# A change to a kernel

A Trainium2 kernel in raw Bass. Each change is traced through the code before it is run; then its result is given, and at the end why.

## The inputs

From the reference program:

~~~python
kernel_name = 'mk_gnn_ffn_d4_gnn_r32_e10b88'
~~~

The reference program's inputs, by name, type and shape:

~~~text
x: float32 [3125, 256]
src: int32 [53125]
dst: int32 [53125]
edge_attr_8: float32 [53125, 8]
edge_weight: float32 [53125]
L0_gnn_W: float32 [4, 256, 64]
L0_gnn_a_src: float32 [4, 64, 1]
L0_gnn_a_dst: float32 [4, 64, 1]
L0_ffn_router_w: float32 [8, 256]
L0_ffn_w1: float32 [8, 256, 256]
L0_ffn_b1: float32 [8, 256]
L0_ffn_w2: float32 [8, 256, 256]
L0_ffn_b2: float32 [8, 256]
L1_gnn_W_rel: float32 [256, 256]
L1_gnn_b_rel: float32 [256]
L1_gnn_W_root: float32 [256, 256]
L1_gnn_gamma: float32 [256]
L1_gnn_beta: float32 [256]
L1_ffn_W1: float32 [256, 1024]
L1_ffn_b1: float32 [1024]
L1_ffn_Wg: float32 [1024, 8]
L1_ffn_bg: float32 [8]
L1_ffn_Wd: float32 [8, 1024, 256]
L1_ffn_bd: float32 [8, 256]
L2_gnn_W1: float32 [256, 256]
L2_gnn_as1: float32 [256]
L2_gnn_ad1: float32 [256]
L2_gnn_b1: float32 [256]
L2_gnn_W2: float32 [256, 256]
L2_gnn_as2: float32 [256]
L2_gnn_ad2: float32 [256]
L2_gnn_b2: float32 [256]
L2_gnn_W3: float32 [256, 256]
L2_gnn_as3: float32 [256]
L2_gnn_ad3: float32 [256]
L2_gnn_b3: float32 [256]
L2_ffn_Wr: float32 [256, 8]
L2_ffn_br: float32 [8]
L2_ffn_ln_g: float32 [8, 256]
L2_ffn_ln_b: float32 [8, 256]
L2_ffn_W1: float32 [8, 256, 1024]
L2_ffn_b1: float32 [8, 1024]
L2_ffn_W2: float32 [8, 1024, 256]
L2_ffn_b2: float32 [8, 256]
L3_gnn_c1_w1: float32 [256, 256]
L3_gnn_c1_b1: float32 [256]
L3_gnn_c1_w2: float32 [256, 256]
L3_gnn_c1_b2: float32 [256]
L3_gnn_c1_g: float32 [256]
L3_gnn_c1_b: float32 [256]
L3_gnn_bn1_g: float32 [256]
L3_gnn_bn1_b: float32 [256]
L3_gnn_c2_w1: float32 [256, 256]
L3_gnn_c2_b1: float32 [256]
L3_gnn_c2_w2: float32 [256, 256]
L3_gnn_c2_b2: float32 [256]
L3_gnn_c2_g: float32 [256]
L3_gnn_c2_b: float32 [256]
L3_gnn_bn2_g: float32 [256]
L3_gnn_bn2_b: float32 [256]
L3_ffn_Wr: float32 [256, 8]
L3_ffn_br: float32 [8]
L3_ffn_W1: float32 [8, 256, 512]
L3_ffn_b1: float32 [8, 512]
L3_ffn_W2: float32 [8, 512, 256]
L3_ffn_b2: float32 [8, 256]
L3_ffn_gamma: float32 [256]
L3_ffn_beta: float32 [256]
~~~

## The kernel

This version passes the check below. Parts that the changes do not touch are left out, as marked.

~~~python
from contextlib import ExitStack
import concourse.bass as bass
from concourse import mybir
F32 = mybir.dt.float32
BF16 = mybir.dt.bfloat16
I32 = mybir.dt.int32
I16 = mybir.dt.int16
U16 = mybir.dt.uint16
ALU = mybir.AluOpType
ACT = mybir.ActivationFunctionType
AX_X = mybir.AxisListType.X
RMAX = bass.bass_isa.ReduceOp.max
N, E, C = 3125, 53125, 256
P = 125
T = N // P
CH = E // P
KH = C // 128
GT = 5
# ... lines 19 to 21 left out
SPAN_T = 2
SPANS_N = -(-T // SPAN_T)
R_CH = CH // T
ROUNDS = CH // R_CH
WIN = 160
assert ROUNDS * R_CH == CH
U = 18
UC = 3
PAD = max(U, R_CH)
BIG = 1.0e30
# ... lines 32 to 34 left out
NX = 8
HEADS = 4
HO = C // HEADS
LN_EPS = 1e-5
class Phase:
    count = 0
# ... lines 41 to 49 left out
    def __exit__(self, *args):
        done = self.stack.__exit__(*args)
# ... lines 52 to 54 left out
    def sb(self, name, shape, dt=F32):
        return self.stack.enter_context(self.nc.sbuf_tensor(self.tag + name, shape, dt))
    def psum(self, name, shape, dt=F32):
        return self.stack.enter_context(self.nc.psum_tensor(self.tag + name, shape, dt))
    def sem(self, name):
        self.sems.append(self.nc.alloc_semaphore(self.tag + name))
        return self.sems[-1]
    def block(self):
        return self.stack.enter_context(self.nc.Block())
class Steps:
    def __init__(self, eng, sem, base=0):
        self.eng, self.sem, self.base, self.n = eng, sem, base, 0
    def __call__(self, ins):
        self.n += 1
        ins.then_inc(self.sem, 1)
        self.eng.wait_ge(self.sem, self.base + self.n)
# ... lines 71 to 76 left out
class Graph:
    def __init__(self, nc, stack):
        def sb(name, shape, dt=F32):
            return stack.enter_context(nc.sbuf_tensor(name, shape, dt))
        self.src = sb("src_col", [P, CH + PAD], I32)
        self.dst = sb("dst_col", [P, CH + PAD], I32)
        self.dstf = sb("dst_value", [P, CH + PAD])
        self.weight = sb("edge_weight_col", [P, CH + PAD])
        self.iota = sb("node_number", [P, N + WIN], I16)
# ... lines 86 to 90 left out
    def rounds_of(self, eng, j, spans=True):
        own = self.range[0:1, int(spans)]
        most = -(-CH // (U if spans else UC))
        rounds = eng.value_load(own[:, 1, tile(j)], min_val=1, max_val=most)
        before = eng.value_load(own[:, 2, tile(j)], min_val=0, max_val=most * T)
# ... lines 96 to 102 left out
        count = eng.value_load(self.windows[0:1, 1, tile(r)], min_val=1, max_val=most)
        before = eng.value_load(self.windows[0:1, 2, tile(r)], min_val=0, max_val=most * ROUNDS)
        return first, count, before
def window_at(nc, first, w):
    at = nc.s_assert_within(first + w * WIN, 0, N - 1, skip_runtime_bounds_check_because="a round's last window starts at or before its last destination")
# ... lines 108 to 110 left out
def load_graph(nc, g, src, dst, weight, x, X):
    with Phase(nc) as ph:
# ... lines 113 to 121 left out
        scratch = ph.sb("scratch", [T, CH])
# ... lines 123 to 131 left out
        made = ph.sem("made")
        counted = ph.sem("counted")
        step = ph.sem("step")
# ... lines 135 to 138 left out
        block = ph.block()
        @block.sync
        def _(sp):
            sp.wait_ge(cleared, 4)
            sp.dma_start(g.dst[:, 0:CH], dst).then_inc(loaded, 16)
            sp.dma_start(g.src[:, 0:CH], src).then_inc(loaded, 16)
            sp.dma_start(g.weight[:, 0:CH], weight).then_inc(loaded, 16)
            sp.dma_start(X[:], rows(x)).then_inc(x_loaded, 16)
            sp.wait_ge(x_loaded, 16)
        @block.gpsimd
        def _(pool):
            pool.memset(g.ident[:], 0.0).then_inc(made, 1)
            pool.wait_ge(made, 1)
            pool.affine_select(out=g.ident[:], in_=g.ident[:], compare_op=ALU.not_equal, fill=1.0, base=0,
                               pattern=[[-1, 128]], channel_multiplier=1).then_inc(made, 1)
# ... lines 154 to 160 left out
        def _(pe):
            pe.wait_ge(made, 2)
            pe.wait_ge(reached, 1)
            for h in range(2):
                last = pe.transpose(turned[:, h, 0:T], reach[:, h:h + 1], g.ident[0:T, 0:T])
            last.then_inc(reach_turned, 1)
        @block.vector
        def _(dve):
# ... lines 169 to 211 left out
            for m, (n, u) in enumerate(((T, UC), (SPANS_N, U))):
                own = g.range[0:1, m]
# ... lines 214 to 242 left out
    then(dve.scalar_tensor_tensor(out=var[:], in0=diff[:], scalar=0.25, in1=var[:], op0=ALU.mult, op1=ALU.add))
# ... lines 244 to 248 left out
def normalize(nc, g, X, XT, XN=None, unit_rows=False, twice=False, table=None):
    with Phase(nc) as ph:
# ... lines 251 to 262 left out
        step = ph.sem("step")
# ... lines 264 to 268 left out
        kept = ph.sem("kept")
        stored = ph.sem("stored")
        block = ph.block()
        if table is not None:
            @block.sync
            def _(sp):
                with sp.Fori(0, NG) as i:
                    sp.wait_ge(slot_kept, (i + 2) * GT)
                    sp.dma_start(table[bass.ds(i * GN, GN), :].rearrange("(t p) c -> p t c", p=P),
                                 XN[:, bass.ds(i * GT, GT), :]).then_inc(stored, 16)
                sp.wait_ge(stored, 16 * NG)
        @block.vector
        def _(dve):
# ... lines 282 to 288 left out
            if unit_rows:
                then(dve.tensor_tensor(b[:], rstd[:], rstd[:], ALU.mult))
                then(dve.tensor_tensor(b[:], b[:], var[:], ALU.mult))
                dve.tensor_scalar(b[:], b[:], float(C), None, ALU.mult).then_inc(var_ready, 1)
# ... lines 293 to 305 left out
            with dve.Fori(0, NG) as i:
                for k in range(GT):
# ... lines 308 to 311 left out
                    dve.tensor_scalar(slot[:, k], X[:, tile(t), :].rearrange("p a c -> p (a c)"), mean[:, tile(t)], rstd[:, tile(t)],
                                      ALU.subtract, ALU.mult).then_inc(slot_ready, 1)
        @block.scalar
        def _(act):
            act.sem_inc(slot_kept, GT)
            act.sem_inc(kept, GT)
# ... lines 318 to 322 left out
            with act.Fori(0, NG) as i:
                for k in range(GT):
# ... lines 325 to 329 left out
                    act.activation(XT[:, :, nodes(i * GT + k)],
                                   turned[:, k, 0:KH * P].rearrange("p (h n) -> p h n", h=KH), ACT.Copy).then_inc(kept, 1)
        @block.tensor
        def _(pe):
            pe.sem_inc(slot_turned, GT)
            with pe.Fori(0, NG) as i:
                for k in range(GT):
                    pe.wait_ge(slot_ready, i * GT + k + 1)
                    pe.wait_ge(kept, i * GT + k + 1)
                    for h in range(KH):
# ... lines 340 to 346 stand in the diff
    with Phase(nc) as ph:
        w = ph.sb("w", [128, KH, full])
        vec = ph.sb("vec", [128, max(len(fold), 1), width])
        prod = ph.sb("prod", [128, width])
        b_row = ph.sb("b_row", [1, width])
        slot = ph.sb("slot", [128, GT, KH, P])
        acc = ph.psum("acc", [P, GT, 512])
        loaded = ph.sem("loaded")
        folded = ph.sem("folded")
        slot_ready = ph.sem("slot_ready")
        multiplied = ph.sem("multiplied")
        kept = ph.sem("kept")
# ... lines 359 to 361 left out
        block = ph.block()
        @block.sync
        def _(sp):
            sp.dma_start(w[:, :, 0:width], weight.rearrange("(h p) n -> p h n", p=128)).then_inc(loaded, 16)
            if bias is not None:
                sp.dma_start(b_row[:], bias).then_inc(loaded, 16)
            for n, (_, v) in enumerate(fold):
                sp.dma_start(vec[:, n], v.partition_broadcast(128)).then_inc(loaded, 16)
            if table:
                with sp.Fori(0, NG) as i:
                    sp.wait_ge(kept, (i + 2) * GT)
                    for dram, lo, n in table:
                        sp.dma_start(dram[bass.ds(i * GN, GN), :].rearrange("(t p) c -> p t c", p=P),
                                     out[:, bass.ds(i * GT, GT), lo:lo + n]).then_inc(stored, 16)
                sp.wait_ge(stored, 16 * NG * len(table))
        @block.vector
        def _(dve):
            dve.wait_ge(loaded, 16 * n_loads)
            then = Steps(dve, folded)
            at = width
            for n, (heads, _) in enumerate(fold):
                for h in range(KH):
                    then(dve.tensor_tensor(prod[:], w[:, h, 0:width], vec[:, n], ALU.mult))
                    then(dve.tensor_reduce(w[:, h, at:at + heads], prod[:].rearrange("p (a c) -> p a c", a=heads), AX_X, ALU.add))
                at += heads
            with dve.Fori(0, NG) as i:
# ... lines 388 to 393 stand in the diff
            pe.wait_ge(loaded, 16 * n_loads)
            if n_folds:
                pe.wait_ge(folded, n_folds)
            with pe.Fori(0, NG) as i:
                for k in range(GT):
                    pe.wait_ge(slot_ready, i * GT + k + 1)
                    pe.wait_ge(kept, i * GT + k + 1)
                    for h in range(KH):
                        last = pe.matmul(acc[:, k, 0:full], slot[:, k, h], w[:, h], start=(h == 0),
                                         stop=(h == KH - 1 and bias is None))
# ... lines 404 to 407 left out
        def _(act):
            act.sem_inc(kept, GT)
            with act.Fori(0, NG) as i:
                for k in range(GT):
                    act.wait_ge(multiplied, (i + 1) * GT + k + 1)
                    act.activation(out[:, tile(i * GT + k), :].rearrange("p a c -> p (a c)"), acc[:, k, 0:full],
                                   ACT.Relu if relu else ACT.Copy).then_inc(kept, 1)
def supply_indices(nc, g, eng, index, index_ready, free, copy):
    def span(j):
        first, rounds, before = g.chunks_of(eng, j)
        with eng.Fori(0, rounds) as i:
            c = chunk_at(nc, first, i)
            for k in range(U):
                eng.wait_ge(free[k], before + i)
                copy(index[:, k:k + 1], g.src[:, bass.ds(c + k, 1)]).then_inc(index_ready, 1)
    with eng.Fori(0, SPANS_N) as j:
        span(j)
def gather_messages(g, pool, table, message, message_ready, index, index_ready):
    total = pool.value_load(g.range[0:1, 1, 2, SPANS_N:SPANS_N + 1], min_val=SPANS_N, max_val=-(-CH // U) * SPANS_N)
    with pool.Fori(0, total) as i:
        for k in range(U):
            pool.wait_ge(index_ready, i * U + k + 1)
            pool.nop(nofuse=True)
            pool.indirect_dma_start(message[:, k, :], None, table,
                                    bass.IndirectOffsetOnAxis(ap=index[:, k:k + 1], axis=0)).then_inc(message_ready[k], 16)
def aggregate(nc, g, table, AT):
    with Phase(nc) as ph:
        index = ph.sb("index", [P, R_CH], I32)
        message = ph.sb("message", [P, R_CH, C])
        spread = ph.sb("spread", [P, R_CH, WIN])
        acc = ph.psum("acc", [128, KH, 512])
        index_ready = ph.sem("index_ready")
# ... lines 440 to 443 left out
        block = ph.block()
        @block.scalar
        def _(act):
            with act.Fori(0, ROUNDS) as r:
                before = g.windows_of(act, r)[2]
                for k in range(R_CH):
                    act.wait_ge(used[k], before)
                    act.copy(index[:, k:k + 1], g.src[:, bass.ds(r * R_CH + k, 1)]).then_inc(index_ready, 1)
        @block.gpsimd
        def _(pool):
            with pool.Fori(0, ROUNDS) as r:
                for k in range(R_CH):
                    pool.wait_ge(index_ready, r * R_CH + k + 1)
                    pool.nop(nofuse=True)
                    pool.indirect_dma_start(message[:, k, :], None, table,
                                            bass.IndirectOffsetOnAxis(ap=index[:, k:k + 1], axis=0)).then_inc(message_ready[k], 16)
        @block.vector
        def _(dve):
            dve.memset(AT[:], 0.0).then_inc(added, 1)
            with dve.Fori(0, ROUNDS) as r:
                first, count, before = g.windows_of(dve, r)
                with dve.Fori(0, count) as w:
                    window = window_at(nc, first, w)
                    for k in range(R_CH):
                        dve.wait_ge(used[k], before + w)
                        dve.tensor_scalar(spread[:, k], g.iota[:, window], g.dstf[:, bass.ds(r * R_CH + k, 1)],
                                          g.weight[:, bass.ds(r * R_CH + k, 1)], ALU.is_equal, ALU.mult).then_inc(spread_ready, 1)
# ... lines 471 to 475 left out
        def _(pe):
            with pe.Fori(0, ROUNDS) as r:
                first, count, before = g.windows_of(pe, r)
                with pe.Fori(0, count) as w:
                    pe.wait_ge(added, before + w + 1)
                    for k in range(R_CH):
                        pe.wait_ge(spread_ready, (before + w) * R_CH + k + 1)
                        pe.wait_ge(message_ready[k], r * 16 + 16)
                        for h in range(KH):
                            last = pe.matmul(acc[:, h, 0:WIN], message[:, k, h * 128:(h + 1) * 128], spread[:, k],
                                             start=(k == 0), stop=(k == R_CH - 1))
# ... lines 487 to 501 stand in the diff
        zero16 = ph.sb("zero16", [P, P], BF16)
        total = ph.sb("total", [P, N], U16)
# ... lines 504 to 517 stand in the diff
        tile_done = ph.sem("tile_done")
        tile_kept = ph.sem("tile_kept")
        looped = ph.sem("looped")
# ... lines 521 to 538 stand in the diff
            dve.tensor_copy(ident16[:], g.ident[0:P, 0:P]).then_inc(setup, 1)
            dve.memset(zero16[:], 0.0).then_inc(setup, 1)
# ... lines 541 to 552 stand in the diff
                    c = chunk_at(nc, first, i, UC)
                    for k in range(UC):
                        dve.wait_ge(used[k], before + i)
                        dve.tensor_scalar(to[:, k], g.iota[:, nodes(j)], g.dstf[:, bass.ds(c + k, 1)], None,
# ... lines 557 to 579 stand in the diff
            with pe.Fori(0, T) as j:
                rounds, before = g.rounds_of(pe, j, spans=False)
                pe.wait_ge(tile_kept, j)
                for b, (lo, hi) in enumerate(SPANS):
                    pe.matmul(acc[:, b, 0:hi - lo], zero16[:], finite(g, lo, hi), start=True, stop=False)
                pe.nop(nofuse=True)
                with pe.Fori(0, rounds) as i:
                    for k in range(UC):
                        pe.wait_ge(ready, (before + i) * (2 * UC) + 2 * k + 2)
                        for b, (lo, hi) in enumerate(SPANS):
                            last = pe.matmul(acc[:, b, 0:hi - lo], to[:, k], from_[:, k, lo:hi], start=False, stop=False)
                        last.then_inc(used[k], 1)
                for b, (lo, hi) in enumerate(SPANS):
                    last = pe.matmul(acc[:, b, 0:hi - lo], zero16[:], finite(g, lo, hi), start=False, stop=True)
                last.then_inc(tile_done, 1)
        @block.scalar
        def _(act):
            with act.Fori(0, T) as j:
                act.wait_ge(tile_done, j + 1)
                act.wait_ge(stored, j * 16)
# ... lines 600 to 607 stand in the diff
                for matrix in expert_rows:
                    sp.dma_start(matrix[bass.ds(v * UN, UN), :].rearrange("(a p) c -> p a c", p=P),
                                 g.zeros[:, 0:C].unsqueeze(1).to_broadcast([P, UT, C])).then_inc(zeroed, 16)
            with sp.Fori(0, T) as j:
                sp.wait_ge(looped, j + 1)
                sp.dma_start(counts[nodes(j), :], total[:]).then_inc(stored, 16)
            sp.wait_ge(zeroed, 32 * (UNITS_MOST + 1))
            sp.wait_ge(stored, 16 * T)
def attend_edges(nc, g, table, prob, X):
    W = C + HEADS
    LAST_SPAN = SPANS_N - 1
    assert LAST_SPAN % 2 == 0
    with Phase(nc) as ph:
        index = ph.sb("index", [P, U], I32)
# ... lines 622 to 626 left out
        acc = ph.psum("acc", [P, 2 * SPAN_T, 512])
        index_ready = ph.sem("index_ready")
# ... lines 629 to 633 left out
        step = ph.sem("step")
        acc_free = ph.sem("acc_free")
        block = ph.block()
        LAST = 3 + SPAN_T
        @block.gpsimd
        def _(pool):
            gather_messages(g, pool, table, message, message_ready, index, index_ready)
        @block.scalar
        def _(act):
            supply_indices(nc, g, act, index, index_ready, message_used, act.copy)
        @block.vector
        def _(dve):
            def feed(j):
                first, rounds, before = g.chunks_of(dve, j)
                with dve.Fori(0, rounds) as i:
                    c = chunk_at(nc, first, i)
                    for k in range(U):
                        dve.wait_ge(used[k], before + i)
                        dve.tensor_scalar(spread[:, k], g.iota[:, nodes(j * SPAN_T, SPAN_T)], g.dstf[:, bass.ds(c + k, 1)], None,
                                          ALU.is_equal).then_inc(spread_ready, 1)
                        dve.tensor_copy(scaled[:, k, C:W], prob[:, bass.ds(c + k, 1), :].rearrange("p a h -> p (a h)")).then_inc(spread_ready, 1)
# ... lines 655 to 702 left out
def softmax_steps(dve, then, act_ready, act_done, count, logits, prob, peak, total, n_rows):
    full = [logits.shape[0], n_rows, logits.shape[-1]]
# ... lines 705 to 710 left out
def first_largest(dve, then, values, order, pick, key, peak, n_rows):
    full = [values.shape[0], n_rows, values.shape[-1]]
# ... lines 713 to 717 left out
def route(nc, g, logits, picks, weight, guard=None):
    K = len(picks)
    with Phase(nc) as ph:
        order_i = ph.sb("order_i", [P, T, NX], I32)
        order = ph.sb("order", [P, T, NX])
        prob = ph.sb("prob", [P, T, NX])
# ... lines 724 to 726 left out
        counted = ph.sem("counted")
        step = ph.sem("step")
        shifted = ph.sem("shifted")
        raised = ph.sem("raised")
        block = ph.block()
        @block.gpsimd
        def _(pool):
            pool.iota(order_i[:], pattern=[[0, T], [-1, NX]], base=NX, channel_multiplier=0).then_inc(counted, 1)
        @block.scalar
        def _(act):
            act.wait_ge(shifted, 1)
            act.activation(prob[:], prob[:], ACT.Exp).then_inc(raised, 1)
# ... lines 739 to 759 left out
def place(nc, g, picks, slot, plan):
    K = len(picks)
    MORE = N // UN
    with Phase(nc) as ph:
# ... lines 764 to 773 left out
        acc = ph.psum("acc", [P, 2, 512])
        made = ph.sem("made")
        picked = ph.sem("picked")
        counted = ph.sem("counted")
        step = ph.sem("step")
        block = ph.block()
        @block.gpsimd
        def _(pool):
            pool.memset(earlier[:], 1.0).then_inc(made, 1)
            pool.wait_ge(made, 1)
            pool.affine_select(out=earlier[:], in_=earlier[:], compare_op=ALU.is_gt, fill=0.0, base=0,
                               pattern=[[1, P]], channel_multiplier=-1).then_inc(made, 1)
            pool.iota(edge_i[:], pattern=[[UN, MORE]], base=UN, channel_multiplier=0).then_inc(made, 1)
        @block.tensor
        def _(pe):
            pe.wait_ge(made, 3)
            pe.wait_ge(picked, 1)
            pe.matmul(acc[:, 0, 0:T * NX], earlier[:], both[:].rearrange("p t e -> p (t e)"), start=True, stop=True)
            pe.matmul(acc[:, 1, 0:T * NX], g.ones[0:P, :], both[:].rearrange("p t e -> p (t e)"), start=True, stop=True).then_inc(counted, 1)
# ... lines 793 to 831 left out
def deal_rows(nc, XN, slot, K, dealt):
    with Phase(nc) as ph:
        index = ph.sb("index", [P, GT, K], I32)
        sent = ph.sb("sent", [P, GT, C])
        index_ready = ph.sem("index_ready")
        sent_ready = ph.sem("sent_ready")
        stored = [ph.sem(f"stored{k}") for k in range(GT)]
        block = ph.block()
        @block.vector
        def _(dve):
            with dve.Fori(0, NG) as i:
                for t in range(GT):
                    dve.wait_ge(stored[t], i * (16 * K))
                    dve.tensor_copy(index[:, t], slot[:, tile(i * GT + t), 0:K].rearrange("p a k -> p (a k)")).then_inc(index_ready, 1)
        @block.scalar
        def _(act):
            with act.Fori(0, NG) as i:
                for t in range(GT):
                    act.wait_ge(stored[t], i * (16 * K))
                    act.copy(sent[:, t], XN[:, tile(i * GT + t), :].rearrange("p a c -> p (a c)")).then_inc(sent_ready, 1)
# ... lines 852 to 863 left out
def collect_rows(nc, made, slot, weight, K, X, keep=None):
    R = GT * K
    BLOCKS = [(k, first, count) for k in range(K) for first, count in PARTS]
    with Phase(nc) as ph:
        index = ph.sb("index", [P, K, GT], I32)
        got = ph.sb("got", [P, R, C])
        index_ready = ph.sem("index_ready")
        gathered = [ph.sem(f"gathered{n}") for n in range(R)]
        used = ph.sem("used")
        kept = ph.sem("kept")
        block = ph.block()
        @block.scalar
        def _(act):
            with act.Fori(0, NG) as i:
                for k, first, count in BLOCKS:
                    act.wait_ge(used, i * R + k * GT + first + count)
                    act.copy(index[:, k, first:first + count],
                             slot[:, bass.ds(i * GT + first, count), k:k + 1].rearrange("p t a -> p (t a)")).then_inc(index_ready, 1)
        @block.gpsimd
        def _(pool):
            with pool.Fori(0, NG) as i:
                for n, (k, first, count) in enumerate(BLOCKS):
                    pool.wait_ge(index_ready, i * len(BLOCKS) + n + 1)
                    pool.nop(nofuse=True)
                    for t in range(first, first + count):
                        pool.indirect_dma_start(got[:, k * GT + t, :], None, made,
                                                bass.IndirectOffsetOnAxis(ap=index[:, k, t:t + 1], axis=0)).then_inc(gathered[k * GT + t], 16)
# ... lines 891 to 905 left out
def experts_on_units(nc, g, dealt, made, plan, w1, b1, w2, b2, hidden, gain=None, offset=None):
    HC = hidden // 128
    one_up = w1.shape[0] == 1
    with Phase(nc) as ph:
# ... lines 910 to 924 left out
        rows_loaded = ph.sem("rows_loaded")
# ... lines 926 to 932 left out
        block = ph.block()
# ... lines 934 to 1039 left out
def sparse_experts(nc, g, logits, XN, X, scratch, K, guard=None, keep=False, **weights):
    dealt, made = scratch
    with ExitStack() as st:
        weight = st.enter_context(nc.sbuf_tensor(f"weight{Phase.count}", [P, T, K], F32))
# ... lines 1044 to 1051 left out
        collect_rows(nc, made, slot, weight, K, X, keep=XN if keep else None)
def experts(nc, g, XT, share, out, w1, b1, w2, hidden, gain=None, offset=None, pairs=4, choose=None):
    HC = hidden // 128
    with Phase(nc) as ph:
# ... lines 1056 to 1072 left out
        block = ph.block()
# ... lines 1074 to 1123 left out
        def _(act):
            with act.Fori(0, pairs) as q:
                for s in range(2):
# ... lines 1127 to 1130 left out
                    with act.Fori(0, NG) as i:
# ... lines 1132 to 1134 left out
                        for first, count in PARTS:
                            for c in range(HC):
                                act.wait_ge(up_done, unit * UP + n + 1)
                                act.activation(hid[:, c, first * P:(first + count) * P], up[:, n % 3, 0:count * P], ACT.Gelu,
                                               bias=b1s[:, s, c:c + 1]).then_inc(hid_ready, 1)
# ... lines 1140 to 1167 left out
        acc = ph.psum("acc", [128, 4, 512])
        loaded = ph.sem("loaded")
        multiplied = ph.sem("multiplied")
        kept = ph.sem("kept")
        block = ph.block()
        @block.sync
        def _(sp):
            for m, (weight, _) in enumerate(inputs):
                sp.dma_start(w[:, m], weight.rearrange("(h p) n -> p h n", p=128)).then_inc(loaded, 16)
            sp.dma_start(b[:], bias).then_inc(loaded, 16)
# ... lines 1178 to 1200 left out
def norm_over_nodes(nc, g, F, gamma, beta, relu, add=None):
# ... lines 1202 to 1212 left out
        step = ph.sem("step")
# ... lines 1214 to 1219 left out
        summed = ph.sem("summed")
        block = ph.block()
        @block.sync
        def _(sp):
            sp.dma_start(gb[:, 0], gamma).then_inc(loaded, 16)
            sp.dma_start(gb[:, 1], beta).then_inc(loaded, 16)
# ... lines 1226 to 1266 left out
        block = ph.block()
        @block.scalar
        def _(act):
            with act.Fori(0, NG) as i:
                for k in range(GT):
                    act.wait_ge(slot_turned, i * GT + k + 1)
                    act.activation(slot[:, k], F[:, :, nodes(i * GT + k)], ACT.Copy).then_inc(slot_ready, 1)
# ... lines 1274 to 1284 left out
        def _(dve):
            dve.sem_inc(added, GT)
            with dve.Fori(0, NG) as i:
                for k in range(GT):
                    dve.wait_ge(slot_turned, (i + 1) * GT + k + 1)
                    o = X[:, tile(i * GT + k), :].rearrange("p a c -> p (a c)")
                    dve.tensor_tensor(o, o, turned[:, k, 0:C], ALU.add).then_inc(added, 1)
def hidden_logits(nc, g, XT, w1, b1, wg, bg, logits):
    hidden = w1.shape[-1]
    HC = hidden // 128
    with Phase(nc) as ph:
# ... lines 1296 to 1310 left out
        kept = ph.sem("kept")
        block = ph.block()
        UP = 2 * HC
        @block.sync
        def _(sp):
            sp.dma_start(w1s[:], w1.rearrange("(h p) n -> p h n", p=128)).then_inc(loaded, 16)
            sp.dma_start(b1s[:], b1).then_inc(loaded, 16)
            sp.dma_start(wgs[:], wg.rearrange("(h p) n -> p h n", p=128)).then_inc(loaded, 16)
            sp.dma_start(bgs[:], bg).then_inc(loaded, 16)
# ... lines 1320 to 1344 left out
        def _(act):
            act.wait_ge(loaded, 64)
            with act.Fori(0, NG) as i:
                for m, (first, count) in enumerate(PARTS):
                    act.wait_ge(gate_done, i * 2)
                    for c in range(HC):
                        act.wait_ge(up_done, i * UP + m * HC + c + 1)
                        act.activation(hid[:, m, c, 0:count * P], up[:, c % 4, 0:count * P], ACT.Gelu,
                                       bias=b1s[:, c:c + 1]).then_inc(hid_ready, 1)
# ... lines 1354 to 1365 left out
def attend_nodes(nc, g, counts, XT, weight, a_src, a_dst, bias, out):
    W = 6
    with Phase(nc) as ph:
# ... lines 1369 to 1380 left out
        H = ph.sb("H", [P, T, C + 1])
        S = ph.sb("S", [P, N])
        count = ph.sb("count", [P, 3, N], U16)
# ... lines 1384 to 1392 left out
        acc = ph.psum("acc", [P, 2, 512])
# ... lines 1394 to 1415 left out
        block = ph.block()
# ... lines 1417 to 1594 left out
def gelu_rows(nc, g, R, XT=None, X=None):
    with Phase(nc) as ph:
# ... lines 1597 to 1600 left out
        kept = ph.sem("kept")
        block = ph.block()
        @block.scalar
        def _(act):
            with act.Fori(0, NG) as i:
                for k in range(GT):
                    act.wait_ge(slot_turned, i * GT + k + 1)
                    act.activation(slot[:, k], R[:, tile(i * GT + k), :].rearrange("p a c -> p (a c)"), ACT.Gelu).then_inc(raised, 1)
# ... lines 1609 to 1620 left out
            def _(dve):
                dve.sem_inc(kept, GT)
                with dve.Fori(0, NG) as i:
                    for k in range(GT):
                        dve.wait_ge(slot_turned, (i + 1) * GT + k + 1)
                        dve.tensor_copy(XT[:, :, nodes(i * GT + k)],
                                        turned[:, k, 0:KH * P].rearrange("p (h n) -> p h n", h=KH)).then_inc(kept, 1)
        else:
            @block.vector
            def _(dve):
                dve.sem_inc(slot_turned, GT)
                with dve.Fori(0, NG) as i:
                    for k in range(GT):
                        dve.wait_ge(raised, i * GT + k + 1)
                        o = X[:, tile(i * GT + k), :].rearrange("p a c -> p (a c)")
                        dve.tensor_tensor(o, o, slot[:, k], ALU.add).then_inc(slot_turned, 1)
CAPACITY = float(-(-N * 125 // (100 * NX)))
def route_whole(nc, g, XT, weight, bias, number, share):
    with Phase(nc) as ph:
# ... lines 1640 to 1645 left out
        prob = ph.sb("prob", [1, 1, NX])
# ... lines 1647 to 1649 left out
        pick = ph.sb("pick", [1, 1, NX])
# ... lines 1651 to 1655 left out
        acc = ph.psum("acc", [P, 512])
        loaded = ph.sem("loaded")
        counted = ph.sem("counted")
        step = ph.sem("step")
        mean_ready = ph.sem("mean_ready")
        multiplied = ph.sem("multiplied")
        shifted = ph.sem("shifted")
# ... lines 1663 to 1665 left out
        block = ph.block()
        @block.sync
        def _(sp):
            sp.dma_start(w[:], weight.rearrange("(h p) n -> p h n", p=128)).then_inc(loaded, 16)
            sp.dma_start(b[:, 0], bias).then_inc(loaded, 16)
        @block.gpsimd
        def _(pool):
            pool.iota(order_i[:], pattern=[[0, 1], [-1, NX]], base=NX, channel_multiplier=0).then_inc(counted, 1)
        @block.tensor
        def _(pe):
            pe.wait_ge(loaded, 32)
            pe.wait_ge(mean_ready, 1)
            for h in range(KH):
                last = pe.matmul(acc[0:1, 0:NX], mean[:, h:h + 1], w[:, h], start=(h == 0), stop=(h == KH - 1))
            last.then_inc(multiplied, 1)
            pe.wait_ge(top_ready, 1)
            pe.matmul(acc[:, 64:66], g.ones[0:1, :], top2[:, 0], start=True, stop=True).then_inc(multiplied, 1)
        @block.scalar
        def _(act):
            for n, x in enumerate((prob, prob2, top2)):
                act.wait_ge(shifted, n + 1)
                act.activation(x[:], x[:], ACT.Exp).then_inc(raised, 1)
# ... lines 1688 to 1718 left out
def route_biases(nc, g, number, share, bias, out):
    with Phase(nc) as ph:
        b = ph.sb("b", [P, 2, C])
        loaded = ph.sem("loaded")
        step = ph.sem("step")
        block = ph.block()
        @block.sync
        def _(sp):
            for n in range(2):
                e = sp.value_load(number[0:1, n:n + 1], min_val=0, max_val=NX - 1)
                sp.dma_start(b[:, n], bias[bass.ds(e, 1), :].rearrange("a c -> (a c)").partition_broadcast(P)).then_inc(loaded, 16)
        @block.vector
        def _(dve):
            then = Steps(dve, step)
            dve.wait_ge(loaded, 32)
            then(dve.tensor_scalar(b[:, 0], b[:, 0], share[:, 0, 0:1], None, ALU.mult))
            then(dve.scalar_tensor_tensor(out=b[:, 0], in0=b[:, 1], scalar=share[:, 0, 1:2], in1=b[:, 0], op0=ALU.mult, op1=ALU.add))
            then(dve.tensor_tensor(out[:], out[:], b[:, 0].unsqueeze(1).to_broadcast([P, T, C]), ALU.add))
def add_layer_norm(nc, g, R, gamma, beta, X, result):
    with Phase(nc) as ph:
# ... lines 1739 to 1749 left out
        step = ph.sem("step")
# ... lines 1751 to 1758 left out
        block = ph.block()
        @block.sync
        def _(sp):
            sp.dma_start(gain[:, 0], gamma.partition_broadcast(P)).then_inc(loaded, 16)
            sp.dma_start(gain[:, 1], beta.partition_broadcast(P)).then_inc(loaded, 16)
            with sp.Fori(0, NG) as i:
                sp.wait_ge(added, (i + 1) * GT)
                sp.dma_start(result[bass.ds(i * GN, GN), :].rearrange("(t p) c -> p t c", p=P), X[:, bass.ds(i * GT, GT), :]).then_inc(stored, 16)
            sp.wait_ge(stored, 16 * NG)
        @block.gpsimd
        def _(pool):
            pool.wait_ge(loaded, 32)
            pool.tensor_tensor(X[:], X[:], gain[:, 1].unsqueeze(1).to_broadcast([P, T, C]), ALU.add).then_inc(offset_added, 1)
        @block.scalar
        def _(act):
# ... lines 1774 to 1776 left out
            with act.Fori(0, NG) as i:
                for k in range(GT):
                    t = i * GT + k
                    o = R[:, tile(t), :].rearrange("p a c -> p (a c)")
                    act.activation(o, o, ACT.Identity, bias=minus[:, tile(t)], scale=rstd[:, tile(t)]).then_inc(normed, 1)
        @block.vector
        def _(dve):
# ... lines 1784 to 1792 left out
            dve.sem_inc(scales_ready, 1)
# ... lines 1794 to 1799 left out
                    xt = X[:, tile(t), :].rearrange("p a c -> p (a c)")
                    dve.wait_ge(normed, t + 1)
                    dve.tensor_tensor(o, o, gain[:, 0], ALU.mult).then_inc(gained, 1)
                    dve.wait_ge(gained, t + 1)
                    dve.tensor_tensor(xt, xt, o, ALU.add).then_inc(added, 1)
def lay_out(inputs):
    import numpy as np
    def own(a):
        return np.ascontiguousarray(a)
    a = {k: np.asarray(v) for k, v in inputs.items()}
# ... lines 1810 to 1815 stand in the diff
    out["L0_ffn_router"] = own(a["L0_ffn_router_w"].T)
    out["L0_ffn_w1"] = own(a["L0_ffn_w1"])
    out["L0_ffn_b1"] = own(a["L0_ffn_b1"].reshape(NX, -1, 128).transpose(2, 0, 1))
    out["L0_ffn_w2"] = own(a["L0_ffn_w2"])
    out["L0_ffn_b2"] = own(a["L0_ffn_b2"])
    out["L1_gnn_W_rel"] = own(a["L1_gnn_W_rel"].T)
    out["L1_gnn_W_root"] = own(a["L1_gnn_W_root"].T)
    for name in ("b_rel", "gamma", "beta"):
        out["L1_gnn_" + name] = own(a["L1_gnn_" + name].reshape(KH, 128).T)
# ... lines 1825 to 1838 left out
    for n in "12":
# ... lines 1840 to 1842 left out
        for name in (f"c{n}_b2", f"c{n}_g", f"c{n}_b", f"bn{n}_g", f"bn{n}_b"):
            out["L3_gnn_" + name] = own(a["L3_gnn_" + name].reshape(KH, 128).T)
    out["L3_ffn_Wr"] = own(a["L3_ffn_Wr"])
    out["L3_ffn_br"] = own(a["L3_ffn_br"].reshape(1, NX))
    out["L3_ffn_b1"] = own(a["L3_ffn_b1"].reshape(NX, -1, 128).transpose(2, 0, 1))
    for name in ("gamma", "beta"):
        out["L3_ffn_" + name] = own(a["L3_ffn_" + name])
    return out
def build(nc, arrays, begin=0, end=8):
    d = {name: nc.dram_tensor("in_" + name, a.shape, mybir.dt.from_np(a.dtype), kind="ExternalInput").ap()
# ... lines 1853 to 1860 stand in the diff
        X = top.enter_context(nc.sbuf_tensor("X", [P, T, C], F32))
        XT = top.enter_context(nc.sbuf_tensor("XT", [128, KH, N], F32))
        g = Graph(nc, top)
        load_graph(nc, g, d["src"], d["dst"], d["edge_weight"], d["x"], X)
# ... lines 1865 to 1876 stand in the diff
                XN = st.enter_context(nc.sbuf_tensor("XN0", [P, T, C], F32))
                logits = st.enter_context(nc.sbuf_tensor("logits0", [P, T, NX], F32))
                normalize(nc, g, X, XT, XN)
                project(nc, g, XT, d["L0_ffn_router"], logits)
                sparse_experts(nc, g, logits, XN, X, scratch, K=2, guard=1e-12, keep=True, hidden=C,
                               **{name: d["L0_ffn_" + name] for name in ("w1", "b1", "w2", "b2")})
        if begin <= 2 < end:
            with ExitStack() as st:
                XN = st.enter_context(nc.sbuf_tensor("XN1", [P, T, C], F32))
                AT = st.enter_context(nc.sbuf_tensor("AT1", [128, KH, N + WIN], F32))
# ... lines 1887 to 1892 left out
        if begin <= 3 < end:
            with ExitStack() as st:
                XN = st.enter_context(nc.sbuf_tensor("XN1f", [P, T, C], F32))
                logits = st.enter_context(nc.sbuf_tensor("logits1", [P, T, NX], F32))
# ... lines 1897 to 1900 left out
        if begin <= 4 < end:
            normalize(nc, g, X, XT, unit_rows=True)
            for n in "123":
                with ExitStack() as st:
                    R = st.enter_context(nc.sbuf_tensor("R2" + n, [P, T, C], F32))
# ... lines 1906 to 1910 left out
        if begin <= 5 < end:
            with ExitStack() as st:
                XN = st.enter_context(nc.sbuf_tensor("XN2", [P, T, C], F32))
                logits = st.enter_context(nc.sbuf_tensor("logits2", [P, T, NX], F32))
# ... lines 1915 to 1918 left out
        if begin <= 6 < end:
            with ExitStack() as st:
# ... lines 1921 to 1923 left out
                for n in "12":
                    c = "L3_gnn_c" + n
                    with ExitStack() as s2:
                        H = s2.enter_context(nc.sbuf_tensor("H3" + n, [P, T, C], F32))
# ... lines 1928 to 1933 left out
        if begin <= 7 < end:
            with ExitStack() as st:
                XN = st.enter_context(nc.sbuf_tensor("XN3", [P, T, C], F32))
                number = st.enter_context(nc.sbuf_tensor("number", [1, 2], I32))
# ... lines 1938 to 1952 left out
~~~

## The check

Each version is built for the chip and then run in the instruction-level simulator with its race detector on. The run must end, and the outputs must be finite and agree with the reference within bounds. A version can fail by a data race, a semaphore race, a deadlock, NaN or inf, wrong values, a read of memory that it has not written, or a refusal by the build. The simulator fills memory that was never written with NaN and refuses most reads of bytes that still belong to an earlier tile.

## Change 1, to the kernel above

~~~diff
--- before.py
+++ after.py
@@ -340,7 +340,7 @@
                         last = pe.transpose(turned[:, k, h * P:(h + 1) * P], slot[:, k, h * 128:(h + 1) * 128],
                                             g.ident[0:P, 0:P])
                     last.then_inc(slot_turned, 1)
-def project(nc, g, XT, weight, out, bias=None, relu=False, table=None, fold=()):
+def project(nc, g, XT, weight, out, bias=None, relu=False, table=None, fold=(), att=None):
     width = weight.shape[-1]
     extra = sum(heads for heads, _ in fold)
     full = width + extra
@@ -388,6 +388,9 @@
                 for k in range(GT):
                     dve.wait_ge(multiplied, i * GT + k + 1)
                     dve.tensor_copy(slot[:, k], XT[:, :, nodes(i * GT + k)]).then_inc(slot_ready, 1)
+            if att is not None:
+                dve.wait_ge(kept, GT + T)
+                then(dve.tensor_copy(att[:], out[:, :, width:full]))
         @block.tensor
         def _(pe):
             pe.sem_inc(multiplied, GT)
@@ -487,15 +490,131 @@
                         last.then_inc(used[k], 1)
 def finite(g, lo, hi):
     return g.iota[:, lo:hi].bitcast(BF16)
-def edge_logits_and_counts(nc, g, tables, prob, counts, expert_rows):
-    SL = CH // T
-    HALVES = ((0, SL - SL // 2), (SL - SL // 2, SL // 2))
-    with Phase(nc) as ph:
-        index = ph.sb("index", [P, 2, SL], I32)
-        got = ph.sb("got", [P, 2, SL, HEADS])
-        logit = ph.sb("logit", [P, CH, HEADS])
+LK = 5
+LE = LK * P
+PIECES = CH // (LK * LK)
+assert PIECES * LK * LK == CH
+def edge_logits(nc, g, att, flat, rows_of, prob):
+    lo_row, hi_row = rows_of
+    with Phase(nc) as ph:
+        own = ph.sb("own", [P, 2, CH], I32)
+        value = ph.sb("value", [P, 2, CH])
+        hi_value = ph.sb("hi_value", [P, 2, CH])
+        lo16 = ph.sb("lo16", [P, 2, CH], BF16)
+        hi16 = ph.sb("hi16", [P, 2, CH], BF16)
+        number_i = ph.sb("number_i", [128, 1], I32)
+        number = ph.sb("number", [128, 1])
+        fit = ph.sb("fit", [32, T])
+        values = ph.sb("values", [P, 2, HEADS, T])
+        misfit = ph.sb("misfit", [32, HEADS, T], BF16)
+        lo = ph.sb("lo", [128, LK, LE], BF16)
+        hi = ph.sb("hi", [32, LK, LE], BF16)
+        one_lo = ph.sb("one_lo", [128, LK, LE])
+        one_hi = ph.sb("one_hi", [32, LK, LE], BF16)
+        found = ph.sb("found", [P, 2 * CH, HEADS])
         part_max = ph.sb("part_max", [P, 1])
         full_max = ph.sb("full_max", [P, 1])
+        acc = ph.psum("acc", [P, LK, 512])
+        own_loaded = ph.sem("own_loaded")
+        counted = ph.sem("counted")
+        step = ph.sem("step")
+        split = ph.sem("split")
+        rows_stored = ph.sem("rows_stored")
+        rows_loaded = [ph.sem(f"rows_loaded{k}") for k in range(LK)]
+        made = ph.sem("made")
+        looked = ph.sem("looked")
+        picked = ph.sem("picked")
+        max_ready = ph.sem("max_ready")
+        max_joined = ph.sem("max_joined")
+        shifted = ph.sem("shifted")
+        done = ph.sem("done")
+        block = ph.block()
+        @block.sync
+        def _(sp):
+            for n in range(2):
+                sp.dma_start(own[:, n], flat[n]).then_inc(own_loaded, 16)
+            sp.wait_ge(split, 1)
+            sp.dma_start(lo_row.rearrange("(n p c) -> p n c", n=2, p=P), lo16[:]).then_inc(rows_stored, 16)
+            sp.dma_start(hi_row.rearrange("(n p c) -> p n c", n=2, p=P), hi16[:]).then_inc(rows_stored, 16)
+            sp.wait_ge(rows_stored, 32)
+            with sp.Fori(0, 2 * PIECES) as i:
+                for k in range(LK):
+                    edges = bass.ds(i * (LK * LE) + k * LE, LE)
+                    sp.wait_ge(made, (i * LK + k + 1) * 2)
+                    sp.dma_start(lo[:, k], lo_row[edges].partition_broadcast(128)).then_inc(rows_loaded[k], 16)
+                    sp.dma_start(hi[:, k], hi_row[edges].partition_broadcast(32)).then_inc(rows_loaded[k], 16)
+        @block.gpsimd
+        def _(pool):
+            pool.iota(number_i[:], pattern=[[1, 1]], base=0, channel_multiplier=1).then_inc(counted, 1)
+            pool.wait_ge(max_ready, 1)
+            pool.partition_all_reduce(full_max[:], part_max[:], P, RMAX).then_inc(max_joined, 1)
+        @block.vector
+        def _(dve):
+            then = Steps(dve, step)
+            dve.sem_inc(made, 2 * LK)
+            dve.sem_inc(picked, LK)
+            dve.wait_ge(own_loaded, 32)
+            then(dve.tensor_copy(value[:], own[:]))
+            then(dve.tensor_scalar(hi_value[:], value[:], 4195.0, None, ALU.mult))
+            then(dve.tensor_copy(own[:], hi_value[:]))
+            then(dve.tensor_scalar(own[:], own[:], 19, None, ALU.arith_shift_right))
+            then(dve.tensor_copy(hi_value[:], own[:]))
+            then(dve.tensor_copy(hi16[:], hi_value[:]))
+            then(dve.scalar_tensor_tensor(out=lo16[:], in0=hi_value[:], scalar=float(-P), in1=value[:], op0=ALU.mult, op1=ALU.add))
+            dve.sem_inc(split, 1)
+            dve.wait_ge(counted, 1)
+            then(dve.tensor_copy(number[:], number_i[:]))
+            then(dve.tensor_scalar(fit[:], g.iota[0:32, 0:T], number[0:32, 0:1], None, ALU.is_equal))
+            for h in range(HEADS):
+                then(dve.tensor_scalar(misfit[:, h], fit[:], 1.0, BIG, ALU.subtract, ALU.mult))
+            for n in range(2):
+                then(dve.tensor_copy(values[:, n], att[:, :, n * HEADS:(n + 1) * HEADS].rearrange("p t h -> p h t")))
+            def make(i, k):
+                dve.wait_ge(rows_loaded[k], (i + 1) * 32)
+                dve.wait_ge(looked, i * LK + k + 1)
+                dve.tensor_scalar(one_lo[:, k], lo[:, k], number[:, 0:1], None, ALU.is_equal).then_inc(made, 1)
+                dve.tensor_scalar(one_hi[:, k], hi[:, k], number[0:32, 0:1], None, ALU.is_equal).then_inc(made, 1)
+            def pick(i, k):
+                dve.wait_ge(looked, i * LK + k + LK + 1)
+                dve.tensor_reduce(found[:, bass.ds(i * (LK * LK) + k * LK, LK), :].rearrange("p c h -> p (c h)"),
+                                  acc[:, k, 0:LK * HEADS * T].rearrange("p (x t) -> p x t", t=T), AX_X, ALU.max).then_inc(picked, 1)
+            make(0, 0)
+            with dve.Fori(0, 2 * PIECES - 1) as i:
+                for k in range(LK):
+                    make(i + (k + 1) // LK, (k + 1) % LK)
+                    pick(i, k)
+            for k in range(LK):
+                if k < LK - 1:
+                    make(2 * PIECES - 1, k + 1)
+                pick(2 * PIECES - 1, k)
+            dve.wait_ge(picked, LK + 2 * PIECES * LK)
+            logit = found[:, 0:CH]
+            then(dve.tensor_tensor(logit, logit, found[:, CH:2 * CH], ALU.add))
+            then(dve.scalar_tensor_tensor(out=logit, in0=logit, scalar=0.2, in1=logit, op0=ALU.mult, op1=ALU.max))
+            then(dve.tensor_tensor(logit, logit, g.weight[:, 0:CH].unsqueeze(2).to_broadcast([P, CH, HEADS]), ALU.mult))
+            dve.tensor_reduce(part_max[:], logit.rearrange("p c h -> p (c h)"), AX_X, ALU.max).then_inc(max_ready, 1)
+            dve.wait_ge(max_joined, 1)
+            dve.tensor_scalar(logit, logit, full_max[:, 0:1], None, ALU.subtract).then_inc(shifted, 1)
+            dve.memset(prob[:, CH:CH + PAD, :], 0.0)
+        @block.tensor
+        def _(pe):
+            pe.sem_inc(looked, LK)
+            for n in range(2):
+                with pe.Fori(n * PIECES, (n + 1) * PIECES) as i:
+                    for k in range(LK):
+                        pe.wait_ge(made, (i * LK + k + 1 + LK) * 2)
+                        pe.wait_ge(picked, i * LK + k + 1)
+                        for u in range(LK):
+                            at = acc[:, k, u * HEADS * T:(u + 1) * HEADS * T]
+                            pe.matmul(at, one_lo[0:P, k, u * P:(u + 1) * P], values[:, n].rearrange("p h t -> p (h t)"), start=True, stop=False)
+                            last = pe.matmul(at, one_hi[0:T, k, u * P:(u + 1) * P], misfit[0:T].rearrange("p h t -> p (h t)"), start=False, stop=True)
+                        last.then_inc(looked, 1)
+        @block.scalar
+        def _(act):
+            act.wait_ge(shifted, 1)
+            act.activation(prob[:, 0:CH, :], found[:, 0:CH], ACT.Exp).then_inc(done, 1)
+def count_edges(nc, g, counts, expert_rows):
+    with Phase(nc) as ph:
         srcf = ph.sb("srcf", [P, CH + PAD])
         from_ = ph.sb("from", [P, UC, N], BF16)
         to = ph.sb("to", [P, UC, P], BF16)
@@ -504,14 +623,6 @@
         ident16 = ph.sb("ident16", [P, P], U16)
         has_loop = ph.sb("has_loop", [P, T])
         acc = ph.psum("acc", [P, len(SPANS), 512])
-        index_ready = [ph.sem(f"index_ready{m}") for m in range(2)]
-        gathered = [ph.sem(f"gathered{m}") for m in range(2)]
-        summed = ph.sem("summed")
-        step = ph.sem("step")
-        max_ready = ph.sem("max_ready")
-        max_joined = ph.sem("max_joined")
-        shifted = ph.sem("shifted")
-        done = ph.sem("done")
         setup = ph.sem("setup")
         ready = ph.sem("ready")
         used = [ph.sem(f"used{k}") for k in range(UC)]
@@ -521,18 +632,6 @@
         zeroed = ph.sem("zeroed")
         stored = ph.sem("stored")
         block = ph.block()
-        @block.gpsimd
-        def _(pool):
-            with pool.Fori(0, T) as r:
-                for m, (lo, count) in enumerate(HALVES):
-                    pool.wait_ge(index_ready[m], 2 * r + 2)
-                    pool.nop(nofuse=True)
-                    for k in range(lo, lo + count):
-                        for n in range(2):
-                            pool.indirect_dma_start(got[:, n, k, :], None, tables[n],
-                                                    bass.IndirectOffsetOnAxis(ap=index[:, n, k:k + 1], axis=0)).then_inc(gathered[m], 16)
-            pool.wait_ge(max_ready, 1)
-            pool.partition_all_reduce(full_max[:], part_max[:], P, RMAX).then_inc(max_joined, 1)
         @block.vector
         def _(dve):
             dve.tensor_copy(srcf[:], g.src[:]).then_inc(setup, 1)
@@ -541,12 +640,6 @@
             dve.memset(has_loop[:, 0:LOOPED], 1.0).then_inc(setup, 1)
             dve.memset(has_loop[:, LOOPED:T], 0.0).then_inc(setup, 1)
             dve.wait_ge(setup, 5)
-            def supply(r, m):
-                lo, count = HALVES[m]
-                dve.tensor_copy(index[:, 0, lo:lo + count], g.src[:, bass.ds(r * SL + lo, count)]).then_inc(index_ready[m], 1)
-                dve.tensor_copy(index[:, 1, lo:lo + count], g.dst[:, bass.ds(r * SL + lo, count)]).then_inc(index_ready[m], 1)
-            supply(0, 0)
-            supply(0, 1)
             with dve.Fori(0, T) as j:
                 first, rounds, before = g.chunks_of(dve, j, spans=False)
                 with dve.Fori(0, rounds) as i:
@@ -557,23 +650,9 @@
                                           ALU.is_equal).then_inc(ready, 1)
                         dve.tensor_scalar(from_[:, k], g.iota[:, 0:N], srcf[:, bass.ds(c + k, 1)], None,
                                           ALU.is_equal).then_inc(ready, 1)
-                for m, (lo, count) in enumerate(HALVES):
-                    dve.wait_ge(gathered[m], (j + 1) * 2 * count * 16)
-                    dve.tensor_tensor(logit[:, bass.ds(j * SL + lo, count), :], got[:, 0, lo:lo + count], got[:, 1, lo:lo + count],
-                                      ALU.add).then_inc(summed, 1)
-                    dve.wait_ge(summed, 2 * j + m + 1)
-                    supply(j + 1, m)
                 dve.wait_ge(tile_kept, j + 1)
                 dve.scalar_tensor_tensor(out=total[:, nodes(j)], in0=ident16[:], scalar=has_loop[:, tile(j)], in1=total[:, nodes(j)],
                                          op0=ALU.mult, op1=ALU.add).then_inc(looped, 1)
-            then = Steps(dve, step)
-            dve.wait_ge(summed, 2 * T)
-            then(dve.scalar_tensor_tensor(out=logit[:], in0=logit[:], scalar=0.2, in1=logit[:], op0=ALU.mult, op1=ALU.max))
-            then(dve.tensor_tensor(logit[:], logit[:], g.weight[:, 0:CH].unsqueeze(2).to_broadcast([P, CH, HEADS]), ALU.mult))
-            dve.tensor_reduce(part_max[:], logit[:].rearrange("p c h -> p (c h)"), AX_X, ALU.max).then_inc(max_ready, 1)
-            dve.wait_ge(max_joined, 1)
-            dve.tensor_scalar(logit[:], logit[:], full_max[:, 0:1], None, ALU.subtract).then_inc(shifted, 1)
-            dve.memset(prob[:, CH:CH + PAD, :], 0.0)
         @block.tensor
         def _(pe):
             pe.wait_ge(setup, 5)
@@ -600,8 +679,6 @@
                 for b, (lo, hi) in enumerate(SPANS):
                     last = act.activation(total[:, lo:hi], acc[:, b, 0:hi - lo], ACT.Copy)
                 last.then_inc(tile_kept, 1)
-            act.wait_ge(shifted, 1)
-            act.activation(prob[:, 0:CH, :], logit[:], ACT.Exp).then_inc(done, 1)
         @block.sync
         def _(sp):
             with sp.Fori(0, UNITS_MOST + 1) as v:
@@ -1810,6 +1887,8 @@
     out = {"x": own(a["x"])}
     for name in ("src", "dst", "edge_weight"):
         out[name] = own(a[name].reshape(CH, P).T)
+    for name in ("src", "dst"):
+        out[name + "_flat"] = own(a[name].reshape(P, CH))
     out["L0_gnn_W"] = own(a["L0_gnn_W"].transpose(1, 0, 2).reshape(C, C))
     out["L0_gnn_a_src"] = own(a["L0_gnn_a_src"].reshape(C))
     out["L0_gnn_a_dst"] = own(a["L0_gnn_a_dst"].reshape(C))
@@ -1853,8 +1932,7 @@
          for name, a in arrays.items()}
     result = nc.dram_tensor("out", (N, C), F32, kind="ExternalOutput").ap()
     table = nc.dram_tensor("node_table", (N, C), F32, kind="Internal").ap()
-    att_src = nc.dram_tensor("att_src", (N, HEADS), F32, kind="Internal").ap()
-    att_dst = nc.dram_tensor("att_dst", (N, HEADS), F32, kind="Internal").ap()
+    rows_of = tuple(nc.dram_tensor(name, (2 * E,), BF16, kind="Internal").ap() for name in ("lo_row", "hi_row"))
     scratch = tuple(nc.dram_tensor(name, ((UNITS_MOST + 1) * UN, C), F32, kind="Internal").ap() for name in ("dealt", "made"))
     counts = nc.dram_tensor("edge_counts", (N, N), U16, kind="Internal").ap()
     with ExitStack() as top:
@@ -1865,12 +1943,15 @@
         if begin <= 0 < end:
             normalize(nc, g, X, XT)
             with ExitStack() as st:
-                H = st.enter_context(nc.sbuf_tensor("H", [P, T, C + 2 * HEADS], F32))
-                project(nc, g, XT, d["L0_gnn_W"], H, fold=((HEADS, d["L0_gnn_a_src"]), (HEADS, d["L0_gnn_a_dst"])),
-                        table=((table, 0, C), (att_src, C, HEADS), (att_dst, C + HEADS, HEADS)))
-            with ExitStack() as st:
                 prob = st.enter_context(nc.sbuf_tensor("prob", [P, CH + PAD, HEADS], F32))
-                edge_logits_and_counts(nc, g, (att_src, att_dst), prob, counts, scratch)
+                with ExitStack() as s2:
+                    att = s2.enter_context(nc.sbuf_tensor("att", [P, T, 2 * HEADS], F32))
+                    with ExitStack() as s3:
+                        H = s3.enter_context(nc.sbuf_tensor("H", [P, T, C + 2 * HEADS], F32))
+                        project(nc, g, XT, d["L0_gnn_W"], H, fold=((HEADS, d["L0_gnn_a_src"]), (HEADS, d["L0_gnn_a_dst"])),
+                                table=((table, 0, C),), att=att)
+                    edge_logits(nc, g, att, (d["src_flat"], d["dst_flat"]), rows_of, prob)
+                count_edges(nc, g, counts, scratch)
                 attend_edges(nc, g, table, prob, X)
         if begin <= 1 < end:
             with ExitStack() as st:
~~~

### Trace

1. The hunks in order.
 - `project` gains `att=None`; after the DVE loop it waits `kept` and copies `out[:, :, width:full]` into `att`.
 - `edge_logits_and_counts` splits. The new `edge_logits` has about 60 KB of SBUF, 5 PSUM banks, DRAM rows `lo_row`/`hi_row`, and semaphores `split`, `rows_stored`, `rows_loaded[k]`, `made`, `looked`, `picked`. It replaces the indirect gathers by one-hot matmuls.
 - `count_edges` keeps the counting and loses `index`, `got`, `logit`, the gpsimd block, `supply`, the softmax tail and the Exp.
 - `lay_out` adds `src_flat` and `dst_flat`, shape [125, 425].
 - `build` drops `att_src`/`att_dst`, adds `rows_of`, and nests `prob`, `att`, `H`.

2. `project`. ACT does `act.sem_inc(kept, GT)` and one increment per tile, so `kept` ends at 5 + 25 = 30. `dve.wait_ge(kept, GT + T)` is 30, met only after all of `H` is written. The added `then` raises `folded` to one above `n_folds`; PE waits only for at least `n_folds`, and DVE waits for its own count. Shapes are [125, 25, 8] on both sides. Fold order puts a_src in columns 256:260 and a_dst in 260:264.

3. Lifetimes. `prob` is opened first, then `att`, then `H`; `H` closes before `edge_logits` and `att` before `count_edges`. `att` is written in `project` under that name. The sync loop in `project` waits `stored` for 16*NG*1, matching the one-entry table. Peak SBUF is roughly 70 KB resident plus 8 KB plus 60 KB, far below the limit.

4. The split of a node number. Is 4195 >> 19 an exact division by 125? 2^19/125 = 4194.304. The excess for v = 3124 is 3124*0.696/524288 = 0.0042, below 1/125 = 0.008. v = 124 gives 520180, under 524288, so 0; v = 125 gives 524375, so 1; v = 3124 gives 13105180/524288 = 24.996, so 24. The product is below 2^24, so the fp32 value and its int32 copy are exact. `lo16` up to 124 and `hi16` up to 24 are exact in BF16. The shift runs on an int32 tile in place with an integer immediate; the Trainium skill's page on DVE scalar operands describes arithmetic shifts as saturating at 32, so 19 is an ordinary amount. How the builder encodes 19 is not printed.

5. DRAM rows. Each DVE step waits on `step`, so `dve.sem_inc(split, 1)` follows finished writes of both 16-bit tiles. SP then stores both and waits `rows_stored` 32, the full count of both DMAs, before any load. That matches the rule on the Trainium skill's page about DMA that a dependent DMA must wait for the first one's full semaphore. Position n*53125 + p*425 + c is edge p*425 + c, the original order of `reshape(P, CH)`.

6. Load ring. `made` starts at 10. Piece 0 needs 2, 4, ..., 10, so five slots load at once. Piece 1, k = 0 needs 12, which is both compares of `make(0, 0)` complete; those are the last reads of `lo[:, 0]` and `hi[:, 0]`. Middle, i = 16, k = 2: the wait is 83*2 = 166 = 10 + 2*78, and compare number 77 (i = 15, k = 2) is the 78th. Last: i = 33, k = 4 ends at 33*3125 + 2500 + 625 = 106250 = 2E, in bounds. Could two DMAs on one `rows_loaded[k]` let a wait pass early? `make` waits (i+1)*32, both DMAs of every trip so far, and the next pair for that k is issued only after that `make` has finished. No foreign increment can fill the count.

7. Compute ring. `looked` starts at 5 and `picked` at 5.
 - `make(0, 0)` waits looked 1. `make(1, 0)` waits 6 = 5 + matmul group 0, so `one_lo[:, 0]` is no longer read.
 - PE for group 0 waits made 12 and picked 1; group 5 waits picked 6, which is `pick(0, 0)` complete, so bank 0 is free.
 - `pick(0, 0)` waits looked 6. Middle group 85 (n = 1, i = 17, k = 0): PE waits made 182 = 10 + 2*86 and picked 86 = 5 + 81, bank 0's previous pick.
 - Last: `pick(33, 4)` waits looked 175 = 5 + 170.
 Is there a cycle? DVE issues `make` one group ahead of `pick`; make m+1 needs only group m-4, already picked, and a load that needs only make m-4. PE for m needs make m and pick m-5. Nothing waits forward, so no deadlock.
 PE and DVE meet in one bank only across these waits; the five [512] fp32 slices are five separate banks, so no collision.

8. PSUM groups. Five u-groups of 100 columns share a bank, 500 of 512. Each runs `start=True` then `start=False` on the same columns before the next start. The Trainium skill's PSUM page says `first_mm` clears bits over the whole bank, not data, and the earlier groups are already closed, so no partial sum is lost. The reduce reads 0:500, all written.

9. Operands of the matmul. fp32 `one_lo[0:125]` against fp32 `values`, K = 125, M = 125; BF16 `one_hi[0:25]` against BF16 `misfit[0:25]`. Partitions agree and start at 0. `number` has 128 rows, all written by iota and copied after `counted`; `lo` and `hi` are broadcast to all 128 and 32 partitions, so no unwritten row is compared. `values` and `misfit` are finished before `made` can reach 12.
 Can -1e30 make a NaN? Misfit products are 0 or -1e30, one nonzero selector per edge, so sums are finite. The matching t gets an addition of 0, so the max returns the attention value itself.

10. Indexing of the result. Output partition q of chunk i*25 + k*5 + u is edge chunk*125 + q, matching `g.weight` laid as `reshape(CH, P).T`. Columns u*100 + h*25 + t reduce to x = u*4 + h, which is `found`'s (c h) order. For i = 17, chunk 425 = CH starts the destination half; the last write ends at 850. `att[p, t]` is node t*125 + p, so lo picks p and hi picks t. `misfit[:, h]` is zero exactly where t equals the partition.

11. Tail. `picked` 175 covers all reduces, then the add, leaky step and weight run with waits. Pool waits `max_ready`, DVE waits `max_joined`, ACT waits `shifted` before Exp into `prob[:, 0:CH]`; the pad memset touches other columns. The maximum covers all edges as before.

12. `count_edges`. Removed increments of `index_ready`, `gathered`, `summed`, `step`, `shifted` go with all their waits. The remaining chain `ready`, `used`, `tile_done`, `tile_kept`, `looped`, `stored` is intact: DVE still waits `tile_kept` j+1 before `total`, ACT still waits `stored`. `setup` still reaches 5.

13. Forecast: no fault follows from the printed lines. The riskiest access is the reload of `lo[:, k]` while DVE may still compare it, closed by `sp.wait_ge(made, (i * LK + k + 1) * 2)`. The residual risk is a builder rule on the shift immediate or on the Fori with a nonzero start. A pass is expected.

Verdict before the run: it passes the check (chance of passing: 86 in 100).

### Result

The version passed the check. It also gave the right result on a Trainium2 chip.

## Why change 1 passed

A near version failed with a data race:

~~~text
RaceCondition: Single-core race (core 0)
WRITE(p4_lo) without proper synchronization with prior op READ(p4_lo) which is DVE instruction #200, but this WRITE is only synchronized with DVE instructions through #199. The current op is SDMA packets on HWDGE queue of SP (qSPDynamicHW) engines 0,1,2,3,4,5,6,7,8,9,10,11,12,13,14,15 (#26 on engine 0).
[cut]
~~~

From that version to this one:

~~~diff
--- before.py
+++ after.py
@@ -570,6 +570,4 @@
             for n in range(2):
                 then(dve.tensor_copy(values[:, n], att[:, :, n * HEADS:(n + 1) * HEADS].rearrange("p t h -> p h t")))
-            dve.sem_inc(made, 2 * LK)
-            dve.wait_ge(made, 4 * LK)
             def make(i, k):
                 dve.wait_ge(rows_loaded[k], (i + 1) * 32)
@@ -605,5 +603,5 @@
                 with pe.Fori(n * PIECES, (n + 1) * PIECES) as i:
                     for k in range(LK):
-                        pe.wait_ge(made, (i * LK + k + 1) * 2 + 4 * LK)
+                        pe.wait_ge(made, (i * LK + k + 1 + LK) * 2)
                         pe.wait_ge(picked, i * LK + k + 1)
                         for u in range(LK):
~~~

The easiest place to break is the reload of `lo[:, k]` and `hi[:, k]` while DVE still compares the old bytes. SP guards it by `sp.wait_ge(made, (i * LK + k + 1) * 2)`. That threshold assumes `made` starts at 10, from the single `dve.sem_inc(made, 2 * LK)`. Trip 1, k = 0 then waits for 12, which is 10 plus both compares of `make(0, 0)`.

The near version runs a second `dve.sem_inc(made, 2 * LK)` before the first `make`, so the base becomes 20. PE was shifted to match by `+ 4 * LK`; SP's threshold was not. Its waits 12 to 20 in trip 1 are met with no compare done, and every later wait is five groups short. The message says the same: an SP DMA writes `p4_lo` while ordered only through DVE #199, and DVE #200 reads it. The message does not say which trip; the read is likely the `one_lo` compare.

Removing the second increment makes 10 the base for SP, and PE's `(i * LK + k + 1 + LK) * 2` uses that same base. The deciding rule comes from the code: every wait on a counter must allow for its starting credits. The passing version was also right on a chip; the near one there: not run.

The trace in hindsight. The forecast was right. Step 6 decided it: base 10, wait 12 for the first reload, and 166 = 10 + 2*78 in the middle; step 7 added PE's 182 = 10 + 2*86 from the same base, and step 13 named the line that the near version defeats. No step's conclusion is false here; only step 4's 0.0042 should read 0.0041, which is still below 0.008. Step 2's `n_folds` rests on left-out lines, as does the resident total in step 3. Step 4 left the encoding of the shift immediate open and step 13 the `Fori` with a nonzero start; the simulator run and the chip run settle both for this kernel.

To carry over. When one semaphore with starting credits gates several engines, recount every waiter's threshold from the total of all initial increments: a credit added for one consumer also releases a producer whose threshold was not moved.
